# A change to a kernel

A Trainium2 kernel in raw Bass. Each change is traced through the code before it is run; then its result is given, and at the end why.

## The inputs

The reference program's inputs, by name, type and shape:

~~~text
x: float32 [4, 256, 256]
ctx_1024: float32 [4, 4096, 256]
mask_Bx1xSxS2_if1: int32 [4, 1, 256, 4096]
L0_xattn_Wv: float32 [16, 16]
L0_xattn_Wk: float32 [16, 16]
L0_xattn_Wq: float32 [16, 16]
L0_xattn_Wo: float32 [256, 256]
L0_xattn_bo: float32 [256]
L0_attn_Wq: float32 [256, 256]
L0_attn_bq: float32 [256]
L0_attn_Wk: float32 [256, 256]
L0_attn_bk: float32 [256]
L0_attn_Wv: float32 [256, 256]
L0_attn_bv: float32 [256]
L0_attn_Wo: float32 [256, 256]
L0_attn_bo: float32 [256]
L0_ffn_Wg: float32 [256, 8]
L0_ffn_We: float32 [256, 256]
L0_ffn_be: float32 [256]
L1_xattn_w_q: float32 [256, 256]
L1_xattn_w_k: float32 [256, 256]
L1_xattn_w_v: float32 [256, 256]
L1_attn_norm_w: float32 [256]
L1_attn_norm_b: float32 [256]
L1_attn_fwd_in_proj_w: float32 [512, 128]
L1_attn_fwd_conv_w: float32 [256, 1, 4]
L1_attn_fwd_conv_b: float32 [256]
L1_attn_fwd_x_proj_w: float32 [40, 256]
L1_attn_fwd_dt_proj_w: float32 [256, 8]
L1_attn_fwd_dt_proj_b: float32 [256]
L1_attn_fwd_A_log: float32 [256, 16]
L1_attn_fwd_D: float32 [256]
L1_attn_fwd_out_proj_w: float32 [128, 256]
L1_attn_bwd_in_proj_w: float32 [512, 128]
L1_attn_bwd_conv_w: float32 [256, 1, 4]
L1_attn_bwd_conv_b: float32 [256]
L1_attn_bwd_x_proj_w: float32 [40, 256]
L1_attn_bwd_dt_proj_w: float32 [256, 8]
L1_attn_bwd_dt_proj_b: float32 [256]
L1_attn_bwd_A_log: float32 [256, 16]
L1_attn_bwd_D: float32 [256]
L1_attn_bwd_out_proj_w: float32 [128, 256]
L1_ffn_tile_sigs: float32 [8, 256]
L1_ffn_W: float32 [8, 256, 256]
L1_ffn_b: float32 [8, 256]
~~~

## The kernel

This version passes the check below. Parts that the changes do not touch are left out, as marked.

~~~python
import math
from contextlib import ExitStack
import concourse.bass as bass
from concourse import mybir
ALU = mybir.AluOpType
ACT = mybir.ActivationFunctionType
AX = mybir.AxisListType
F32 = mybir.dt.float32
BF16 = mybir.dt.bfloat16
I32 = mybir.dt.int32
U32 = mybir.dt.uint32
P = 128
B, S, E, SK = 4, 256, 256, 4096
H, D = 16, 16
# ... lines 15 to 24 left out
EX = 8
# ... lines 26 to 57 left out
FIRST_P = -(H + LEAD)
CROSS_PER = 4
GROUPS = H // HG
# ... lines 61 to 64 left out
CTX_CHUNKS = SK // 512
CTX_UNITS = T * CTX_CHUNKS
CTX_SLOT = [46 * 4 + 1, 55 * 4, 64 * 4, 73 * 4]
CTX_TURN = CTX_UNITS + 2
CHUNKS_HELD = 3
DUE = {
    "ao": [(19, 1), (35, 1), (49, 1), (65, 2)], "out": [(19, 3), (35, 3), (49, 3), (66, 3)],
    "xm": [(21, 1), (37, 1), (51, 3), (67, 2)], "logits": [(23, 3), (39, 3), (52, 3), (68, 3)],
    "h": [(24, 3), (40, 3), (53, 3), (69, 3)], "place": [(27, 3), (43, 3), (55, 3), (70, 3)],
    "xc": [(32, 1), (44, 3), (56, 3), (72, 0)], "q": [(36, 1), (48, 1), (57, 1), (72, 2)],
# ... lines 75 to 81 stand in the diff
FIRST_KT = 8
INTRO = {4: 1, 6: 2, 8: 3}
MASK_LAG = 4
MASK_PIECES = B * S * SK // (P * MASK_PIECE) // B
SMALLEST, LARGEST = 1.0e-12, 1.0e12
def cross_it(p, slot):
    m = CROSS_PER * (p - FIRST_P) + slot
    return m if m < CROSS_ITS else None
def unit_bank(unit):
    return (0, 2, 5)[unit % 3] if unit < RING_UNITS else 2 * (unit % 2)
def last_user(unit):
    if unit < RING_UNITS + 2:
        return unit - 3
    return unit - 2
def due(name, p, slot):
    return [b for b in range(B) if DUE[name][b] == (p, slot)]
def due_after(name, p):
    return [b for b in range(B) if DUE[name][b][0] == p - 1 and DUE[name][b][1] == 3]
def due_before(name, p, slot):
    return due(name, p, slot - 1) if slot else due(name, p - 1, CROSS_PER - 1)
def ctx_unit(p, slot, first=0):
    for b in range(B):
        i = CROSS_PER * p + slot - first - CTX_SLOT[b]
        if 0 <= i < CTX_UNITS:
            return b, i % T, i // T
    return None
def pass_start(i):
    return SSM_P[i // 2] + i % 2 * (N_HALF // 2)
def passes(offset, p):
    return [i for i in range(2 * B) if pass_start(i) + offset == p]
def place_of(n):
    return n % 3 if n < N_HALF else (3, 2, 0, 1)[n % 4]
def place_left_by(n):
    return n - 3 if n < N_HALF else n - 4
def halves(offset, p, odd):
# ... lines 117 to 122 stand in the diff
        VW = HG * VP + 32 - VP
        bounds = [0, SK, 2 * SK]
        for width in (KT * HG * D, KT * VW, KT * VW, HG * 2 * S, HG * 2 * S, GROUPS * B * S, MASK_PIECE, MASK_PIECE):
# ... lines 126 to 149 left out
        decay = [cut(arena, start, 4, S) for start in (3072, 15360)]
        w3 = cut(arena, 16384, C, EX, E)
# ... lines 152 to 174 left out
        du4 = [cut(early, 6662 + 1024 * i, 4, S) for i in range(2)]
        dt4 = [cut(late, start, 4, S) for start in (0, 3072)]
        bc = [cut(late, 1024 + 512 * i, 2, S) for i in range(BC_HELD)]
        hc = [cut(late, 4096 + 1024 * i, 4, S) for i in range(3)]
# ... lines 179 to 233 left out
        xmT = sb("xmT", [P, C, S])
# ... lines 235 to 244 left out
        place = sb("place", [P, T, EX])
# ... lines 246 to 293 left out
        ao_ready, sums_made, sums_taken = sem("ao_ready"), sem("sums_made"), sem("sums_taken")
# ... lines 295 to 299 left out
        c_turned, c_pT, c_pv, o_ready = sem("c_turned"), sem("c_pT"), sem("c_pv"), sem("o_ready")
        ssm_loaded, a_exp, a_ready, ssm_zeroed, ssm_consts = sem("ssm_loaded"), sem("a_exp"), sem("a_ready"), sem("ssm_zeroed"), sem("ssm_consts")
        xs_ready, xs2_ready, cv_ready, u_ready, xcd_ready = sem("xs_ready"), sem("xs2_ready"), sem("cv_ready"), sem("u_ready"), sem("xcd_ready")
        rows_stored, bc_loaded, act_step, l_ready, dt_ready = sem("rows_stored"), [sem(f"bc_loaded{i}") for i in range(BC_HELD)], sem("act_step"), sem("l_ready"), sem("dt_ready")
        du_ready, wide_stored, wide_loaded, y_started = sem("du_ready"), sem("wide_stored"), [sem(f"wide_loaded{i}") for i in range(2)], sem("y_started")
        decay_ready, scanned, hc_ready, summed, gated = sem("decay_ready"), sem("scanned"), sem("hc_ready"), sem("summed"), sem("gated")
        ffn_loaded, fx_ready, foh_ready = sem("ffn_loaded"), sem("fx_ready"), sem("foh_ready")
        y_made, y_used, stored = sem("y_made"), sem("y_used"), sem("stored")
        gen = {n: sem(f"gen_{n}") for n in ("scores", "copied", "taken", "shifted", "exp", "value_placed", "pv", "acc", "turned", "turn", "heads", "step")}
        gen_dma = [{n: sem(f"gen_{n}{b}") for n in ("key_loaded", "value_loaded", "top_stored", "top_loaded")} for b in range(B)]
        gen_left, gen_cleared = [sem(f"gen_left{b}") for b in range(B)], [sem(f"gen_cleared{b}") for b in range(B)]
        slots = ps[:, 0:HG, :]
        acc, S_, T_, M_ = ps[:, 4, 0:S], ps[:, 5, :], ps[:, 6, :], ps[:, 7, :]
# ... lines 313 to 319 stand in the diff
        misc, branch = {}, {}
        block = ctx.enter_context(nc.Block())
        @block.tensor
        def _(pe):
# ... lines 324 to 326 left out
            def cross_scores(m):
# ... lines 328 to 330 left out
                elif kk == 0:
# ... lines 332 to 336 left out
                for i in range(2):
                    unit = 2 * m + i
                    if last_user(unit) >= 0:
                        pe.wait_ge(exp_done, last_user(unit) + 1)
                    first = unit_bank(unit)
                    for u in range(2):
                        k0 = (2 * kk + u) * P
                        for j in (2 * i, 2 * i + 1):
                            rows = slice(32 * j, 32 * j + 32)
                            mm = pe.matmul(ps[:, first + j - 2 * i, u * S:(u + 1) * S], kx[n % 2][rows, k0:k0 + P], qpad[rows, n % GROUPS, b * S:(b + 1) * S],
# ... lines 347 to 398 left out
            def general_batch(b, m):
# ... lines 400 to 416 left out
                for g in range(GROUPS):
# ... lines 418 to 423 left out
                    if g:
                        pe.wait_ge(s_["turn"], g)
# ... lines 426 to 435 left out
                pe.wait_ge(s_["turn"], GROUPS)
# ... lines 437 to 486 left out
            def turn_pm(p):
                pe.wait_ge(pm_ready, p + 1)
                pe.wait_ge(sums_taken, p)
# ... lines 490 to 560 left out
            def ctx_scores(b, t, m):
                n, chunk = b * CTX_UNITS + m * T + t, b * CTX_CHUNKS + m
                if n == b * CTX_UNITS:
                    pe.wait_ge(misc_taken, misc["q", b] + 1)
                    pe.wait_ge(c_pT, b * CTX_UNITS)
# ... lines 566 to 572 left out
            def ctx_turn(b, t, w):
                n = b * CTX_UNITS + w * T + t
                pe.wait_ge(c_exp, b * CTX_CHUNKS + w // 2 * T + t + 1)
                pe.wait_ge(c_copied, (b + 1) * CTX_UNITS)
                if n >= 2:
                    pe.wait_ge(c_pT, n - 1)
# ... lines 579 to 582 left out
            def ctx_products(b, t, w):
# ... lines 584 to 588 left out
                pe.wait_ge(c_pT, n + 1)
# ... lines 590 to 630 left out
            def add_states(i, h):
                n = i * N_HALF + h
                pe.wait_ge(hc_ready, n + 1)
                k = h // QUADS
                for j in range(4):
                    mm = pe.matmul(y_of(i)[32 * j:32 * j + 32, k * S:(k + 1) * S], fold4[:], hc[place_of(n)][:, j], start=False, stop=(h == N_HALF - 1), skip_group_check=True)
# ... lines 637 to 645 left out
            def ffn_logits(b):
# ... lines 647 to 649 left out
                for t in range(T):
                    for c in range(C):
                        mm = pe.matmul(M_[:, t * EX:(t + 1) * EX], xmT[:, c, t * P:(t + 1) * P], sig[:, c, :], start=(c == 0), stop=(c == C - 1))
# ... lines 653 to 662 left out
                for t in range(T):
                    mm = pe.matmul(M_[:, t * E:(t + 1) * E], ohT[0:EX, t * P:(t + 1) * P], fbias[0:EX, :], start=True, stop=True)
                mm.then_inc(misc_made, 1)
# ... lines 666 to 675 stand in the diff
            pe.matmul(ps[:, 5, 0:2 * P], wqd, wkd.rearrange("p c s -> p (c s)"), start=True, stop=True).then_inc(fold_made, 1)
            pe.wait_ge(ident_ready, 1)
            pe.wait_ge(x0_ready, 1)
            for c in range(C):
                for t in range(T):
                    mm = pe.transpose(ps[:, 7, c * S + t * P:c * S + (t + 1) * P], xn[:, t, c * P:(c + 1) * P], ident[:])
# ... lines 682 to 684 left out
            def first_queries(groups):
                for g in groups:
                    pe.matmul(ps[:, 4 + g, 0:S], Mpad[:, g % 2, :], xnT[:, g // 2, :], start=True, stop=True).then_inc(q_made, 1)
            first_queries(range(1))
            for p in range(FIRST_P, LAST_P):
                done = p - 1
                for slot in range(CROSS_PER):
# ... lines 692 to 698 left out
                    elif cross_it(p, slot - 1) == CROSS_ITS - 1 or (slot == 0 and cross_it(p - 1, CROSS_PER - 1) == CROSS_ITS - 1):
                        cross_products(CROSS_ITS - 1)
                    unit = ctx_unit(p, slot)
                    if unit is not None:
                        ctx_scores(*unit)
                    unit = ctx_unit(p, slot, CTX_TURN)
                    if unit is not None:
                        ctx_turn(*unit)
                    unit = ctx_unit(p, slot, CTX_TURN + 1)
                    if unit is not None:
                        ctx_products(*unit)
                    h, d = (p + LEAD) // H, (p + LEAD) % H
# ... lines 711 to 730 left out
                    if slot == 1:
                        if 0 <= p + 1 < B * H and (p + 1) % H:
# ... lines 733 to 738 left out
                    if slot == 2:
                        if 0 <= done < B * H:
# ... lines 741 to 743 left out
                    if slot == 3:
                        n = (p - FIRST_P) // CROSS_PER - 1
                        if (p - FIRST_P) % CROSS_PER == 0 and 0 <= n < B * GROUPS and n % GROUPS < GROUPS - 1:
# ... lines 747 to 753 left out
                        if 0 <= p < B * H:
                            b, q = p // H, p % H
# ... lines 756 to 770 left out
                    for b in due("place", p, slot):
# ... lines 772 to 777 left out
                    for b in due("o", p, slot):
                        pe.wait_ge(o_ready, T * (b + 1))
                        turn_rows("o", b, o)
# ... lines 781 to 789 stand in the diff
                            turn_xs(b)
                        for i in passes(-4, p):
                            make_xz("z", i)
                        for i in passes(-3, p):
                            make_xd(i)
                        for i, half in halves(1, p, 0):
                            add_states(i, half)
                    if slot == 2:
                        for i in passes(-2, p):
# ... lines 799 to 808 stand in the diff
                            make_xz("xc", i)
                        for i in passes(-3, p):
                            make_dt(i)
# ... lines 812 to 818 stand in the diff
        def _(sp):
            x = a["x"].rearrange("b (t p) d -> b p t d", p=P)
            def load_group(n):
# ... lines 822 to 888 left out
            def load_states(i, half):
# ... lines 890 to 892 left out
                if n >= BC_HELD:
                    sp.wait_ge(hc_ready, n - BC_HELD + 1)
                elif n == 0:
                    sp.wait_ge(s_made, B * H)
                elif n == 2:
                    sp.wait_ge(pm_ready, B * H)
                part = rows[i].rearrange("(w q n) s -> q n w s", w=2, q=QUADS)[q]
                for c in range(4):
                    sp.dma_start(bc[n % BC_HELD][32 * c:32 * c + 32], part[c].partition_broadcast(32)).then_inc(bc_loaded[n % BC_HELD], 16)
# ... lines 902 to 906 left out
            def load_wide(i, k):
                if k == 0:
                    sp.wait_ge(wide_stored, 32 * (i + 1))
                if i:
                    sp.wait_ge(hc_ready, (i - 1) * N_HALF + (k + 1) * QUADS)
                elif k == 0:
                    sp.wait_ge(s_made, B * H)
                else:
                    sp.wait_ge(pm_ready, B * H)
                for w, tile in ((0, dt4[k]), (1, du4[k])):
# ... lines 917 to 933 left out
            for c in range(C):
                sp.dma_start(w3[:, c], a["w3"][:, c * P:(c + 1) * P, :].rearrange("x p n -> p x n")).then_inc(ffn_loaded, 16)
            for p in range(CTX_SLOT[0] // CROSS_PER, LAST_P):
                for slot in range(CROSS_PER):
                    for b in range(B):
                        i = CROSS_PER * p + slot - CTX_SLOT[b] - T
                        if i % T == 0 and 0 <= i < CTX_UNITS and b * CTX_CHUNKS + i // T + CHUNKS_HELD < B * CTX_CHUNKS:
                            load_keys(b * CTX_CHUNKS + i // T + CHUNKS_HELD)
                        i -= CTX_TURN + 1
                        if i % T == 0 and 0 <= i < CTX_UNITS and b * CTX_CHUNKS + i // T + CHUNKS_HELD < B * CTX_CHUNKS:
# ... lines 944 to 953 left out
                        for i in passes(0, p):
                            load_wide(i, 1)
                    if slot >= 2:
# ... lines 957 to 963 stand in the diff
        @block.gpsimd
        def _(pool):
            step = Chain(pool, pool_step)
            def root(k):
                pool.wait_ge(var_ready, k + 1)
                pool.tensor_tensor(rstd[:], ve[:], mhalf[:], ALU.pow).then_inc(rstd_ready, 1)
# ... lines 970 to 977 left out
            def add_bias0(b):
                pool.wait_ge(wo_loaded, 32)
                pool.wait_ge(x0_ready, b + 1)
                pool.tensor_tensor(X[:, b * T:(b + 1) * T], X[:, b * T:(b + 1) * T], bo0[:].unsqueeze(1).to_broadcast([P, T, E]), ALU.add).then_inc(bo0_added, 1)
# ... lines 982 to 984 left out
            def find_bad(b):
                pool.wait_ge(mask_checked, MASK_PIECES * (b + 1))
                step(pool.tensor_tensor(mfold[:, 0:4], mzero[:, b, 0:4], mzero[:, b, 4:8], ALU.add))
                step(pool.tensor_tensor(mfold[:, 0:2], mfold[:, 0:2], mfold[:, 2:4], ALU.add))
                step(pool.tensor_tensor(mfold[:, 4:5], mfold[:, 0:1], mfold[:, 1:2], ALU.add))
                step(pool.tensor_scalar(mfold[:, 5:6], mfold[:, 4:5], 0.5, None, ALU.is_lt))
                pool.wait_ge(checked, b + 1)
                step(pool.tensor_tensor(mfold[:, 6:7], mfold[:, 5:6], least[:], ALU.mult))
                pool.tensor_scalar(bad[:], mfold[:, 6:7], -1.0, 1.0, ALU.mult, ALU.add).then_inc(bad_ready, 1)
            def general_batch(b):
                s_ = {**gen, **gen_dma[b]}
                keep4 = gkeep[:].unsqueeze(1).to_broadcast([P, HG, S])
                neg4 = gneg[:].unsqueeze(1).to_broadcast([P, HG, S])
                flat = lambda tile: tile[:].rearrange("p j q -> p (j q)")
# ... lines 999 to 1007 left out
                def masked(it, steps):
                    n = it * 8 + steps
                    pool.tensor_scalar(gneg[:], gm[:], 0.0, None, ALU.is_equal).then_inc(s_["step"], 1)
                    pool.wait_ge(s_["step"], n + 1)
                    pool.sem_inc(passed, 1)
                    pool.tensor_scalar(gkeep[:], gneg[:], -1.0, 1.0, ALU.mult, ALU.add).then_inc(s_["step"], 1)
                    pool.wait_ge(s_["step"], n + 2)
                    pool.sem_inc(passed, 1)
                    pool.tensor_scalar(gneg[:], gneg[:], NEG, None, ALU.mult).then_inc(s_["step"], 1)
                    pool.wait_ge(s_["step"], n + 3)
                    pool.wait_ge(s_["copied"], it + 1)
                    pool.tensor_tensor(gs[:], gs[:], keep4, ALU.mult).then_inc(s_["step"], 1)
                    pool.wait_ge(s_["step"], n + 4)
                    pool.tensor_tensor(gs[:], gs[:], neg4, ALU.add).then_inc(s_["step"], 1)
                    pool.wait_ge(s_["step"], n + 5)
                    pool.sem_inc(passed, 1)
                for g in range(GROUPS):
                    first = 2 * g * KT
                    extra = 5 * g
                    def largest(k, it):
                        load_keys(g, k, it)
                        masked(it, extra)
                        pool.partition_all_reduce(flat(gM), flat(gs), P, bass.bass_isa.ReduceOp.max).then_inc(s_["step"], 1)
                        pool.wait_ge(s_["step"], it * 8 + extra + 6)
                        pool.dma_start(tops[bass.ds(k, 1), :], flat(gM)[0:1, :]).then_inc(s_["top_stored"], 16)
                        pool.wait_ge(s_["top_stored"], (k + (g * KT + 1)) * 16)
                        pool.sem_inc(s_["step"], 2)
# ... lines 1035 to 1039 left out
                    for i in range(P // KT):
                        pool.dma_start(flat(gM)[i * KT:(i + 1) * KT, :], tops).then_inc(s_["top_loaded"], 16)
                    pool.wait_ge(s_["top_loaded"], (g + 1) * (P // KT) * 16)
                    pool.partition_all_reduce(flat(gM), flat(gM), P, bass.bass_isa.ReduceOp.max).then_inc(s_["step"], 1)
# ... lines 1044 to 1054 left out
                        pool.sem_inc(s_["step"], 3)
# ... lines 1056 to 1059 left out
                    pool.wait_ge(s_["turn"], g + 1)
                    n = (first + 2 * KT) * 8 + extra + 1
                    pool.tensor_tensor(gone[:], gturn[:, :, :, D], gone_m[:], ALU.pow).then_inc(s_["step"], 1)
                    pool.wait_ge(s_["step"], n + 1)
                    pool.sem_inc(passed, 1)
                    pool.tensor_tensor(heads[:, :, g * HG * D:(g + 1) * HG * D].rearrange("p t (j d) -> p t j d", d=D), gturn[:, :, :, 0:D],
                                       gone[:].unsqueeze(3).to_broadcast([P, T, HG, D]), ALU.mult).then_inc(s_["heads"], 1)
                    pool.sem_inc(s_["step"], 3)
# ... lines 1068 to 1072 left out
            def keep_top(p):
                i = p % 2
                pool.wait_ge(picked, PICKS * (p + 1))
                if p:
                    pool.wait_ge(pm_turned, p)
                pool.tensor_scalar(pm[:], work[:, i], LOW, None, ALU.is_equal).then_inc(sel_ready, 1)
# ... lines 1079 to 1084 stand in the diff
            pool.wait_ge(pool_step, 2)
            pool.affine_select(out=ident[:], in_=ident[:], compare_op=ALU.not_equal, fill=1.0, base=0,
                               pattern=[[-1, P]], channel_multiplier=1).then_inc(ident_ready, 1)
            pool.memset(kx[0][:, FIRST_KT * P:], 0.0).then_inc(kx_zeroed, 1)
            root(0)
# ... lines 1090 to 1107 left out
            roots = [B]
            for p in range(FIRST_P, LAST_P):
                h, d = (p + LEAD) // H, (p + LEAD) % H
# ... lines 1111 to 1115 left out
                if p - FIRST_P + 1 in INTRO:
                    root(INTRO[p - FIRST_P + 1])
                if 0 <= p - 1 < B * H:
# ... lines 1119 to 1130 left out
                n = (p - FIRST_P) // CROSS_PER + 1
                if (p - FIRST_P) % CROSS_PER == 1 and n < B * GROUPS:
                    place_values(n)
                if ending and d == 2:
                    root(roots[0])
                    roots[0] += 1
                    pool.wait_ge(xn_ready, h + 1)
                    pool.tensor_tensor(X[:, h * T:(h + 1) * T], X[:, h * T:(h + 1) * T], bo[:].unsqueeze(1).to_broadcast([P, T, E]), ALU.add).then_inc(bo_added, 1)
                for b in due_after("out", p):
                    root(roots[0])
                    roots[0] += 1
                for b in due_after("logits", p):
                    if b < B - 1:
                        pool.wait_ge(oh_ready, b + 1)
                        total = ohsum[:, b + 1, :]
                        step(pool.tensor_tensor(total, oh[:, T * b, :], oh[:, T * b + 1, :], ALU.add))
                        if b:
# ... lines 1148 to 1155 stand in the diff
                    step(pool.tensor_tensor(fold4[:], ident[:, 0:32], ident[:, 32:64], ALU.add))
                    step(pool.tensor_tensor(fold4[:], fold4[:], ident[:, 64:96], ALU.add))
                    step(pool.tensor_tensor(fold4[:], fold4[:], ident[:, 96:128], ALU.add))
# ... lines 1159 to 1165 left out
                for b in batches(-6, p):
                    root(roots[0])
                    root(roots[0] + 1)
                    roots[0] += 2
                    pool.wait_ge(xs_ready, b + 1)
                    pool.wait_ge(ssm_loaded, SSM_LOADS)
                    step(pool.tensor_tensor(xs, xs, nw.unsqueeze(1).to_broadcast([P, T, E]), ALU.mult))
                    pool.tensor_tensor(xs, xs, nb.unsqueeze(1).to_broadcast([P, T, E]), ALU.add).then_inc(xs2_ready, 1)
# ... lines 1174 to 1180 stand in the diff
        def _(act):
            def cross_exp(m):
                if m >= 2:
                    act.wait_ge(pv_done, m - 1)
                for i in range(2):
                    act.wait_ge(scores_made, 2 * m + i + 1)
                    first = unit_bank(2 * m + i)
                    act.activation(probs[m % 2][:, 2 * i:2 * i + 2], ps[:, first:first + 2, :], ACT.Exp, scale=1.0 / 16.0).then_inc(exp_done, 1)
# ... lines 1189 to 1221 left out
            def take_sums(p):
# ... lines 1223 to 1226 left out
                act.copy(sums[:, :, j, :], T_[:, 0:T * VP].rearrange("p (t v) -> p t v", t=T)).then_inc(sums_taken, 1)
            def general_batch(b):
# ... lines 1229 to 1235 left out
                for g in range(GROUPS):
# ... lines 1237 to 1255 left out
                    act.copy(gturn[:].rearrange("p t j v -> p (t j v)"), M_[:, 0:S]).then_inc(s_["turn"], 1)
                act.sem_inc(gen_left[b], 1)
                act.wait_ge(gen_cleared[b], 1)
            def ctx_copy(b, t, m):
                n = b * CTX_UNITS + m * T + t
                act.wait_ge(c_scores, n + 1)
                if b:
                    act.wait_ge(c_turned, b * CTX_UNITS)
# ... lines 1264 to 1270 left out
            def ctx_pT(b, t, w):
# ... lines 1272 to 1275 left out
                act.copy(cpT[:, n % 2], c_bank(n)).then_inc(c_pT, 1)
# ... lines 1277 to 1306 left out
            def decays(i, half):
# ... lines 1308 to 1313 left out
                if n >= 2:
                    act.wait_ge(scanned, n - 1)
# ... lines 1316 to 1324 left out
            act.copy(Mpad[:].rearrange("p c s -> p (c s)"), ps[:, 5, 0:2 * P]).then_inc(fold_copied, 1)
            act.wait_ge(x0_turned, 1)
            act.copy(flat_c(xnT), ps[:, 7, :]).then_inc(x0_copied, 1)
            act.wait_ge(q_made, 1)
            act.copy(qpad[:, 0, 0:S], ps[:, 4, 0:S]).then_inc(q_first, 1)
            for p in range(FIRST_P, LAST_P):
# ... lines 1331 to 1335 left out
                for slot in range(CROSS_PER):
                    m = cross_it(p, slot)
                    unit = ctx_unit(p, slot, 1)
                    if unit is not None:
                        ctx_copy(*unit)
                    unit = ctx_unit(p, slot, CTX_TURN + 1)
# ... lines 1342 to 1367 left out
                    if slot == 1:
                        if 0 <= done < B * H:
# ... lines 1370 to 1374 left out
                    if slot == 2:
                        if 0 <= p + 1 < B * H and (p + 1) % H:
# ... lines 1377 to 1380 left out
                    if slot == 3:
# ... lines 1382 to 1384 left out
                        elif ending and d == 2:
                            take_scores(p + 1)
                        elif 0 <= done < B * H:
# ... lines 1388 to 1391 left out
                    for b in taken("xm"):
                        take_misc(flat_c(xmT), M_, "xm", b)
# ... lines 1394 to 1399 left out
                    if slot == 0:
                        if p == SSM_P[0] - 6:
# ... lines 1402 to 1408 left out
                            make_log(i)
                        for i in passes(0, p):
                            decays(i, 0)
# ... lines 1412 to 1420 stand in the diff
                            gates(b)
                        for b in batches(-5, p):
                            take_misc(flat_c(xT), M_, "xs", b)
                        for i in passes(-3, p):
                            take_xd(i)
                        for i, half in halves(-1, p, 0):
                            if half:
                                decays(i, half)
# ... lines 1429 to 1437 left out
        def _(dve):
            count = [0]
            def step(ins):
                count[0] += 1
                ins.then_inc(dve_step, 1)
                dve.wait_ge(dve_step, count[0])
            def normalise(k, x, out):
# ... lines 1445 to 1447 left out
                dve.tensor_scalar(ve[:], mv[:, :, 1], EPS, None, ALU.add).then_inc(var_ready, 1)
                dve.wait_ge(rstd_ready, k + 1)
                step(dve.tensor_scalar(out[:, 0], x[:, 0], mv[:, 0, 0:1], rstd[:, 0:1], ALU.subtract, ALU.mult))
                return dve.tensor_scalar(out[:, 1], x[:, 1], mv[:, 1, 0:1], rstd[:, 1:2], ALU.subtract, ALU.mult)
            def check_mask(i):
# ... lines 1453 to 1455 left out
                dve.tensor_scalar(mjunk[:], mstage[i % 2], 0.0, 0.0, ALU.is_equal, ALU.add, accum_out=mzero[:, i // MASK_PIECES, i % MASK_PIECES:i % MASK_PIECES + 1]).then_inc(mask_checked, 1)
            def divide(b, g):
# ... lines 1458 to 1460 left out
                dve.tensor_tensor(heads[:, :, g * HG * D:(g + 1) * HG * D].rearrange("p t (j d) -> p t j d", d=D), turned[:, :, :, 0:D],
                                  recip[:, :, g * HG:(g + 1) * HG].unsqueeze(3).to_broadcast([P, T, HG, D]), ALU.mult).then_inc(misc_taken, 1)
            def check(b):
                r = recip[:].rearrange("p t h -> p (t h)")
                step(dve.tensor_scalar(chk[:], r, SMALLEST, None, ALU.is_ge))
                step(dve.scalar_tensor_tensor(out=chk[:], in0=r, scalar=LARGEST, in1=chk[:], op0=ALU.is_le, op1=ALU.mult))
                dve.tensor_reduce(least[:], chk[:], AX.X, ALU.min).then_inc(checked, 1)
            def add(b, name):
                x = X[:, b * T:(b + 1) * T].rearrange("p t e -> p (t e)")
                dve.wait_ge(misc_made, misc[name, b] + 1)
                dve.tensor_tensor(x, x, M_, ALU.add).then_inc(misc_taken, 1)
                dve.wait_ge(misc_taken, misc[name, b] + 1)
            def add_v(b):
                dve.wait_ge(misc_made, misc["v", b] + 1)
                dve.tensor_tensor(v[:, b % 2 * T:(b % 2 + 1) * T, :, 0:D], M_.rearrange("p (t h d) -> p t h d", t=T, d=D),
                                  bv[:].rearrange("p (h d) -> p h d", d=D).unsqueeze(1).to_broadcast([P, T, H, D]), ALU.add).then_inc(misc_taken, 1)
            def divide_self(p):
                b, g, j = where(p)
                dve.wait_ge(sums_taken, p + 1)
                step(dve.reciprocal(srecip[:], sums[:, :, :, D]))
                dve.tensor_tensor(ao[:, :, g * HG * D:(g + 1) * HG * D].rearrange("p t (j d) -> p t j d", d=D), sums[:, :, :, 0:D],
                                  srecip[:].unsqueeze(3).to_broadcast([P, T, HG, D]), ALU.mult).then_inc(ao_ready, 1)
            def choose(b):
# ... lines 1484 to 1493 left out
                dve.tensor_scalar(lmax[:], best[:, :, 0], -1.0, None, ALU.mult).then_inc(lmax_ready, 1)
            def add_bias(b):
                dve.wait_ge(misc_made, misc["h", b] + 1)
                dve.tensor_tensor(hb[:], M_.rearrange("p (t e) -> p t e", t=T), be[:].unsqueeze(1).to_broadcast([P, T, E]), ALU.add).then_inc(misc_taken, 1)
            def add_expert(b):
                dve.wait_ge(den_ready, T * (b + 1))
                step(dve.reciprocal(gate[:], den[:]))
                dve.wait_ge(misc_made, misc["place", b] + 1)
                dve.tensor_tensor(place[:], M_[:, 0:T * EX].rearrange("p (t e) -> p t e", t=T), oh[:, T * b:T * (b + 1)], ALU.mult).then_inc(misc_taken, 1)
                dve.wait_ge(misc_taken, misc["place", b] + 1)
# ... lines 1504 to 1506 left out
                for t in range(T):
                    x = X[:, T * b + t]
                    step(dve.scalar_tensor_tensor(out=x, in0=hb[:, t], scalar=keep[:, t:t + 1], in1=x, op0=ALU.mult, op1=ALU.add))
            def ctx_max(b, t, m):
                dve.wait_ge(c_copied, b * CTX_UNITS + 2 * T * m + t + 3)
                dve.reduce_max(mx[:, t, m:m + 1], sc[:, t, m * 1024:(m + 1) * 1024], AX.X).then_inc(c_max, 1)
            def ctx_top(b):
                dve.wait_ge(c_max, (b + 1) * CTX_CHUNKS)
                step(dve.tensor_reduce(cmax[:], mx[:], AX.X, ALU.max))
                dve.tensor_scalar(cmax[:], cmax[:], -1.0 / 16.0, None, ALU.mult).then_inc(c_nmax, 1)
            def ctx_divide(b):
                dve.wait_ge(c_exp, (b + 1) * CTX_CHUNKS)
                step(dve.tensor_reduce(crecip[:], cden[:], AX.X, ALU.add))
                step(dve.reciprocal(crecip[:], crecip[:]))
                dve.wait_ge(c_pv, (b + 1) * CTX_UNITS)
                for t in range(T):
                    dve.tensor_scalar(o[:, t], c_acc[t], crecip[:, t:t + 1], None, ALU.mult).then_inc(o_ready, 1)
            def ssm_norms(b):
# ... lines 1525 to 1527 left out
                dve.tensor_tensor(x, x, xs, ALU.add).then_inc(dve_step, 1)
# ... lines 1529 to 1531 left out
            def convolve(i):
# ... lines 1533 to 1535 left out
                for k in range(C):
                    tap = lambda n: xcp[:, k, n:n + S]
                    step(dve.tensor_scalar(cvv[:, k, :], tap(TAPS - 1), cw[:, d, k, TAPS - 1:TAPS], cb[:, d, k:k + 1], ALU.mult, ALU.add))
                    for n in range(TAPS - 1):
                        ins = dve.scalar_tensor_tensor(out=cvv[:, k, :], in0=tap(n), scalar=cw[:, d, k, n:n + 1], in1=cvv[:, k, :], op0=ALU.mult, op1=ALU.add)
# ... lines 1541 to 1543 left out
            def add_log(i):
                dve.wait_ge(l_ready, i + 1)
                dve.scalar_tensor_tensor(out=dt, in0=cvv, scalar=0.0, in1=dt, op0=ALU.max, op1=ALU.add).then_inc(dt_ready, 1)
# ... lines 1547 to 1549 left out
                dve.tensor_tensor(du, dt, xcs, ALU.mult).then_inc(du_ready, 1)
            def half_states(i, half):
                n, k = i * N_HALF + half, half // QUADS
                if n == 0:
                    dve.wait_ge(pm_ready, B * H)
                if n == 1:
                    dve.wait_ge(sums_made, B * H)
                if half % QUADS == 0:
                    dve.wait_ge(wide_loaded[k], 128 * (i + 1))
# ... lines 1559 to 1574 stand in the diff
                dve.wait_ge(summed, N_HALF * (i + 1))
                part = gx[:, d] if d == 0 else gx[:, d, :, ::-1]
                dve.tensor_tensor(part, y_of(i).rearrange("p (c s) -> p c s", c=C), sz[i % 3], ALU.mult).then_inc(gated, 1)
# ... lines 1578 to 1589 left out
            def ffn_start(b):
                x = X[:, b * T:(b + 1) * T].rearrange("p t e -> p (t e)")
                dve.wait_ge(misc_made, misc["fb", b] + 1)
                dve.tensor_tensor(yb.rearrange("p t e -> p (t e)"), x, M_, ALU.add).then_inc(misc_taken, 1)
                dve.wait_ge(misc_taken, misc["fb", b] + 1)
            def ffn_add(b, n):
                t, pair, unit = n // (EX // 2), n % (EX // 2), b * EX + n
                dve.wait_ge(y_made, unit + 1)
                y = yb[:, t]
                step(dve.scalar_tensor_tensor(out=y, in0=y_pair(unit)[:, 0], scalar=foh[:, t, 2 * pair:2 * pair + 1], in1=y, op0=ALU.mult, op1=ALU.add))
                out_y = X[:, b * T + t] if pair == EX // 2 - 1 else y
                dve.scalar_tensor_tensor(out=out_y, in0=y_pair(unit)[:, 1], scalar=foh[:, t, 2 * pair + 1:2 * pair + 2], in1=y, op0=ALU.mult, op1=ALU.add).then_inc(y_used, 1)
                dve.wait_ge(y_used, unit + 1)
            def between(p, turn):
                h, d = (p + LEAD) // H, (p + LEAD) % H
                ending = 0 <= h < B and p + LEAD >= 0
                b = INTRO.get(p - FIRST_P)
                if turn == 4 and p - FIRST_P + 1 in INTRO:
                    normalise_x0(INTRO[p - FIRST_P + 1])
                if b and turn == 0:
                    take_dve(xnT[:].rearrange("p c s -> p (c s)"), M_, "x0", b)
                if b and turn in (1, 3):
                    c = turn // 2
                    take_dve(qpad[:, 2 * c:2 * c + 2, b * S:(b + 1) * S], M_.rearrange("p (g s) -> p g s", g=2), "q0", b, c)
                if turn == 5 and p - FIRST_P == 5:
                    take_dve(W2[:].rearrange("p c n -> p (c n)"), M_, "W2")
                if turn == 5 and p - FIRST_P == 7:
                    take_dve(G[:].rearrange("p c n -> p (c n)"), M_, "G")
                if turn == 1:
                    for i in passes(5, p):
                        gate_pass(i)
                    n = (p - 1 - FIRST_P) // CROSS_PER - 1
                    if (p - 1 - FIRST_P) % CROSS_PER == 0 and 0 <= n < B * GROUPS and n % GROUPS < GROUPS - 1:
                        divide(n // GROUPS, n % GROUPS)
                    if p - 1 >= 0 and (p - 1) // H < B and (p - 1) % H == 0:
                        add_v((p - 1) // H)
                    if 0 <= p - 2 < B * H and (p - 2) % HG == HG - 1:
                        divide_self(p - 2)
                    for b in due_after("out", p):
                        dve.wait_ge(bo_added, b + 1)
                        add(b, "out")
                        normalise(norms[0], X[:, b * T:(b + 1) * T], xm).then_inc(xm_ready, 1)
                        norms[0] += 1
                    for b in due_after("logits", p):
                        choose(b)
                    for b in due_after("h", p):
                        if b < B - 1:
                            add_bias(b)
                    for b in due_after("place", p):
# ... lines 1639 to 1642 left out
                    for b in due_after("octx", p):
                        add(b, "octx")
                    if p == SSM_P[0] - 5:
                        dve.wait_ge(a_exp, 1)
                        dve.tensor_scalar(A, A, -1.0, None, ALU.mult).then_inc(a_ready, 1)
                    for b in batches(-6, p):
                        ssm_norms(b)
                if turn == 2 and 0 <= p - FIRST_P - MASK_LAG < B * MASK_PIECES:
                    check_mask(p - FIRST_P - MASK_LAG)
                for b in range(B):
                    after = 2 * (CROSS_PER * p - CTX_SLOT[b]) + turn
# ... lines 1654 to 1656 left out
                for b in range(B):
                    after = 2 * (CROSS_PER * p - CTX_SLOT[b]) + turn
                    if after == 4 * CTX_CHUNKS:
                        ctx_max(b, 0, 3)
                        ctx_max(b, 1, 3)
# ... lines 1662 to 1668 stand in the diff
                    for i, half in halves(0, p, 0):
                        half_states(i, half)
                    for b in due_after("h", p):
                        if b == B - 1:
                            add_bias(b)
                    for b in due_after("place", p):
                        if b == B - 1:
                            add_expert(b)
                            normalise(norms[0], X[:, b * T:(b + 1) * T], xc).then_inc(xc_ready, 1)
                            norms[0] += 1
# ... lines 1679 to 1687 stand in the diff
                        convolve(i)
                if turn == 5:
                    for i, half in halves(0, p, 1):
                        half_states(i, half)
# ... lines 1692 to 1697 stand in the diff
                    divide(h, GROUPS - 1)
                    dve.wait_ge(misc_taken, misc["acc", h, GROUPS - 1] + 1)
                    check(h)
                if turn == 0 and ending and d == 2:
                    dve.wait_ge(bo0_added, h + 1)
                    add(h, "projected")
                    normalise(norms[0], X[:, h * T:(h + 1) * T], xn).then_inc(xn_ready, 1)
                    norms[0] += 1
            def select(p):
# ... lines 1707 to 1713 left out
                for turn in range(TOPK // 8):
                    between(p, turn)
                    n = base + 4 * turn
                    for t in range(T):
                        if turn:
                            dve.wait_ge(picked, n - T + t + 1)
                        dve.max(top[:, t, turn], s[:, i, t] if turn == 0 else work[:, i, t]).then_inc(picked, 1)
                    for t in range(T):
                        dve.wait_ge(picked, n + t + 1)
                        dve.match_replace(work[:, i, t], top[:, t, turn], s[:, i, t] if turn == 0 else work[:, i, t], LOW).then_inc(picked, 1)
# ... lines 1724 to 1732 left out
            for g in range(1, GROUPS):
                dve.wait_ge(q_made, g + 1)
                dve.tensor_copy(qpad[:, g, 0:S], ps[:, 4 + g, 0:S]).then_inc(q_copied, 1)
            dve.memset(v[:], 1.0).then_inc(dve_step, 1)
            count[0] += 1
            for p in range(FIRST_P, LAST_P):
                if 0 <= p < B * H:
                    select(p)
                else:
                    for turn in range(TOPK // 8):
                        between(p, turn)
def program(nc, a, out, tops, rows, wide):
    with ExitStack() as ctx:
        X = ctx.enter_context(nc.sbuf_tensor("X", [P, ROWS, E], F32))
        ident = ctx.enter_context(nc.sbuf_tensor("ident", [P, P], F32))
        ps = ctx.enter_context(nc.psum_tensor("ps", [P, 8, 512], F32))
# ... lines 1749 to 1801 left out
~~~

## The check

Each version is built for the chip and then run in the instruction-level simulator with its race detector on. The run must end, and the outputs must be finite and agree with the reference within bounds. A version can fail by a data race, a semaphore race, a deadlock, NaN or inf, wrong values, a read of memory that it has not written, or a refusal by the build. The simulator fills memory that was never written with NaN and refuses most reads of bytes that still belong to an earlier tile.

## Change 1, to the kernel above

~~~diff
--- before.py
+++ after.py
@@ -75,7 +75,9 @@
     "o": [(55, 2), (64, 1), (73, 1), (82, 1)], "octx": [(57, 3), (64, 3), (73, 3), (82, 3)],
 }
 SSM_P = [64, 72, 80, 89]
+FFN_P = [72, 76, 80, 89]
 N_HALF = N_STATE // 2
+FIRST_DRIVEN = 2
 QUADS = N_STATE // 4
 BC_HELD = 4
 MASK_PIECE = 1024
@@ -117,6 +119,8 @@
     return [(i, 2 * (p - offset - pass_start(i)) + odd) for i in range(2 * B) if 0 <= p - offset - pass_start(i) < N_HALF // 2]
 def batches(offset, p):
     return [b for b in range(B) if SSM_P[b] + offset == p]
+def ffn_batches(offset, p):
+    return [b for b in range(B) if FFN_P[b] + offset == p]
 def attention(nc, a, X, ps, ident, tops, rows, wide, out):
     ctx, sb, sem = scope(nc, "attn")
     with ctx:
@@ -313,7 +317,8 @@
         c_bank = lambda n: ps[:, n % 2, :]
         c_acc = [ps[:, 4, 0:E], ps[:, 4, E:2 * E]]
         y_of = lambda i: ps[:, 2 + i % 2, :]
-        y_pair = lambda n: ps[:, 5 + n % 2, :].rearrange("p (e n) -> p e n", e=2)
+        y_pair = lambda n: ps[:, n % 2, :].rearrange("p (e n) -> p e n", e=2)
+        drive = ps[:, 5:7, :].rearrange("p i n -> p (i n)")
         SSM_LOADS, FFN_LOADS = 16 * 11, 16 * 4
         where = lambda p: (p // H, p % H // HG, p % HG)
         PICKS = 4 * (TOPK // 8)
@@ -666,10 +671,12 @@
             def ffn_products(b, n):
                 t, pair, unit = n // (EX // 2), n % (EX // 2), b * EX + n
                 pe.wait_ge(ffn_loaded, FFN_LOADS)
+                if unit == 0:
+                    pe.wait_ge(c_pT, B * CTX_UNITS)
                 if unit >= 2:
                     pe.wait_ge(y_used, unit - 1)
                 for c in range(C):
-                    mm = pe.matmul(ps[:, 5 + unit % 2, :], xmT[:, c, t * P:(t + 1) * P], w3[:, c, 2 * pair:2 * pair + 2, :].rearrange("p e n -> p (e n)"),
+                    mm = pe.matmul(ps[:, unit % 2, :], xmT[:, c, t * P:(t + 1) * P], w3[:, c, 2 * pair:2 * pair + 2, :].rearrange("p e n -> p (e n)"),
                                    start=(c == 0), stop=(c == C - 1))
                 mm.then_inc(y_made, 1)
             pe.wait_ge(fold_loaded, 32)
@@ -781,9 +788,9 @@
                     for b in due("octx", p, slot):
                         project_o(b)
                     if slot == 0:
-                        for b in batches(11, p):
+                        for b in ffn_batches(11, p):
                             ffn_logits(b)
-                        for b in batches(12, p):
+                        for b in ffn_batches(12, p):
                             ffn_bias(b)
                     if slot == 1:
                         for b in batches(-5, p):
@@ -799,10 +806,10 @@
                             start_y(i)
                         for b in batches(9, p):
                             project_ssm(b)
-                        for b in batches(10, p):
+                        for b in ffn_batches(10, p):
                             pe.wait_ge(fx_ready, b + 1)
                             turn_rows("fx", b, xm)
-                        for b in batches(11, p):
+                        for b in ffn_batches(11, p):
                             turn_choice(b)
                     if slot == 3:
                         for i in passes(-5, p):
@@ -812,7 +819,7 @@
                         for i, half in halves(1, p, 1):
                             add_states(i, half)
                     for b in range(B):
-                        n = CROSS_PER * (p - SSM_P[b] - 12) + slot - 1
+                        n = CROSS_PER * (p - FFN_P[b] - 12) + slot - 1
                         if 0 <= n < EX:
                             ffn_products(b, n)
         @block.sync
@@ -957,7 +964,7 @@
                         for i, half in halves(-2, p, slot % 2):
                             load_states(i, half)
                     if slot == 0:
-                        for b in batches(15, p):
+                        for b in ffn_batches(15, p):
                             sp.wait_ge(y_used, EX * (b + 1))
                             sp.dma_start(out[b].rearrange("(t p) d -> p t d", p=P), X[:, b * T:(b + 1) * T, :]).then_inc(stored, 16)
             sp.wait_ge(stored, 16 * B)
@@ -1079,6 +1086,13 @@
                 pool.wait_ge(sel_ready, p + 1)
                 pool.wait_ge(e_ready, T * (p + 1))
                 pool.tensor_tensor(pm[:], pm[:], e[:, i], ALU.mult).then_inc(pm_ready, 1)
+            def weigh_states(i, half):
+                n = i * N_HALF + half
+                if n < FIRST_DRIVEN:
+                    return
+                states = hc[place_of(n)]
+                pool.wait_ge(scanned, n + 1)
+                pool.tensor_tensor(states, states, bc[n % BC_HELD][:, 1].unsqueeze(1).to_broadcast([P, 4, S]), ALU.mult).then_inc(hc_ready, 1)
             pool.memset(kx[0][:, 0:FIRST_KT * P], 0.0).then_inc(kx_zeroed, 1)
             pool.memset(mhalf[:], -0.5).then_inc(pool_step, 1)
             pool.memset(ident[:], 0.0).then_inc(pool_step, 1)
@@ -1148,8 +1162,9 @@
                             step(pool.tensor_tensor(total, total, ohsum[:, b, :], ALU.add))
                         pool.sem_inc(ohsum_ready, 1)
                 for b in due_after("place", p):
-                    root(roots[0])
-                    roots[0] += 1
+                    if b < B - 1:
+                        root(roots[0])
+                        roots[0] += 1
                 if p == CTX_SLOT[0] // CROSS_PER + 3:
                     for i in range(2):
                         pool.memset(decay[i], 0.0).then_inc(ssm_zeroed, 1)
@@ -1174,7 +1189,15 @@
                 if p == SSM_P[0] - 4:
                     pool.wait_ge(misc_taken, misc["qk", B - 1, GROUPS - 1] + 1)
                     pool.memset(xcp[:, :, 0:TAPS - 1], 0.0).then_inc(ssm_zeroed, 1)
-                for b in batches(9, p):
+                for i, half in halves(0, p, 0):
+                    weigh_states(i, half)
+                for b in due_after("place", p):
+                    if b == B - 1:
+                        root(roots[0])
+                        roots[0] += 1
+                for i, half in halves(0, p, 1):
+                    weigh_states(i, half)
+                for b in ffn_batches(9, p):
                     root(roots[0])
                     roots[0] += 1
         @block.scalar
@@ -1412,9 +1435,9 @@
                         for i, half in halves(0, p, 1):
                             decays(i, half)
                     if slot == 3:
-                        for b in batches(10, p):
+                        for b in ffn_batches(10, p):
                             take_misc(flat_c(xmT), M_, "fx", b)
-                        for b in batches(11, p):
+                        for b in ffn_batches(11, p):
                             take_misc(ohT[0:EX, :], M_[0:EX, 0:T * P], "fo", b)
                     if slot == 2:
                         for b in due_after("logits", p):
@@ -1559,16 +1582,23 @@
                 states = hc[place_of(n)]
                 slot_b, slot_c = bc[n % BC_HELD][:, 0], bc[n % BC_HELD][:, 1]
                 dve.wait_ge(bc_loaded[n % BC_HELD], 64 * (n // BC_HELD + 1))
+                flat = lambda tile: tile.rearrange("p j s -> p (j s)")
+                driven = n >= FIRST_DRIVEN
+                if n == FIRST_DRIVEN:
+                    dve.wait_ge(sums_taken, B * H)
+                elif driven:
+                    dve.wait_ge(scanned, n)
+                inputs = drive if driven else flat(states)
+                step(dve.tensor_tensor(inputs.rearrange("p (j s) -> p j s", j=4), slot_b.unsqueeze(1).to_broadcast([P, 4, S]), du4[k], ALU.mult))
                 if n == N_HALF:
                     dve.wait_ge(misc_made, misc["out", B - 1] + 1)
                 elif place_left_by(n) >= 0:
                     dve.wait_ge(summed, place_left_by(n) + 1)
-                step(dve.tensor_tensor(states, slot_b.unsqueeze(1).to_broadcast([P, 4, S]), du4[k], ALU.mult))
                 dve.wait_ge(decay_ready, n + 1)
-                flat = lambda tile: tile.rearrange("p j s -> p (j s)")
-                dve.tensor_tensor_scan(flat(states), flat(decay[n % 2]), flat(states), 0.0, ALU.mult, ALU.add).then_inc(scanned, 1)
-                dve.wait_ge(scanned, n + 1)
-                dve.tensor_tensor(states, states, slot_c.unsqueeze(1).to_broadcast([P, 4, S]), ALU.mult).then_inc(hc_ready, 1)
+                dve.tensor_tensor_scan(flat(states), flat(decay[n % 2]), inputs, 0.0, ALU.mult, ALU.add).then_inc(scanned, 1)
+                if not driven:
+                    dve.wait_ge(scanned, n + 1)
+                    dve.tensor_tensor(states, states, slot_c.unsqueeze(1).to_broadcast([P, 4, S]), ALU.mult).then_inc(hc_ready, 1)
             def gate_pass(i):
                 d = i % 2
                 dve.wait_ge(misc_taken, misc["z", "ssm", i] + 1)
@@ -1662,7 +1692,7 @@
                         ctx_top(b)
                     if after == 8 * CTX_CHUNKS + 6:
                         ctx_divide(b)
-                    n = 4 * (p - SSM_P[b] - 12) + turn // 2 - 2
+                    n = 4 * (p - FFN_P[b] - 12) + turn // 2 - 2
                     if turn % 2 == 1 and 0 <= n < EX:
                         ffn_add(b, n)
                 if turn == 2:
@@ -1679,9 +1709,9 @@
                 if turn == 3:
                     for i in passes(-2, p):
                         add_log(i)
-                    for b in batches(11, p):
+                    for b in ffn_batches(11, p):
                         choose_tile(b)
-                    for b in batches(12, p):
+                    for b in ffn_batches(12, p):
                         ffn_start(b)
                 if turn == 4:
                     for i in passes(-4, p):
@@ -1692,6 +1722,7 @@
                 if turn == 6:
                     for b in batches(9, p):
                         add(b, "sout")
+                    for b in ffn_batches(9, p):
                         normalise(norms[0], X[:, b * T:(b + 1) * T], xm).then_inc(fx_ready, 1)
                         norms[0] += 1
                 if turn == 5 and ending and d == 0:
~~~

### Trace

1. Hunks, in order.
   - `FFN_P = [72, 76, 80, 89]`, `FIRST_DRIVEN = 2` and `ffn_batches` are new names.
   - `y_pair` moves from PSUM banks 5 and 6 to 0 and 1. `drive` is banks 5 and 6 as 1024 fp32 columns.
   - `ffn_products` writes banks 0 and 1, and unit 0 waits `c_pT`.
   - The FFN stages on PE, SP, ACT and DVE move from `SSM_P` to `FFN_P`.
   - Pool gains `weigh_states` (hc, bc, `scanned`, `hc_ready`), and the last "place" root moves between its two calls. The FFN root uses `ffn_batches(9)`.
   - `half_states` writes its product to `drive` from n = 2, scans from there into `states`, and leaves the C product to Pool.
   - DVE turn 6 splits the "sout" add from the FFN norm.

2. Operand legality. The `drive` write is a VectorE tensor_tensor with two SBUF inputs and an fp32 PSUM output, `ps` being F32, so the 4-byte write rule is met. The scan reads `decay` from SBUF and `inputs` from PSUM, which is one PSUM tensor input; the Trainium skill's PSUM page allows VectorE at most one. `weigh_states` touches only `hc` and `bc`, both SBUF, so GpSimd never meets PSUM. Shapes: `drive` is [128, 1024], viewed as [128, 4, 256], equal to `du4[k]` and to the broadcast `slot_b`.

3. Are banks 5 and 6 free at n = 2 (p = 65, turn 2)? Bank 6 is `T_`, and `act.copy(sums..., T_...)` increments `sums_taken`; the new `dve.wait_ge(sums_taken, B * H)` closes it. Bank 5 is `S_`; its last scores feed `e`, and n = 0 waits `pm_ready` 64, which Pool raises after `e_ready`. Cross units use bank 5 only while `unit < RING_UNITS`, long before. Could an unseen xz, xd or dt product use these banks? The old FFN pairs occupied 5 and 6 from p = 76, beside `make_xd(5)` at p = 77, with only `ffn_loaded` and `y_used` waits. That version is clean, so those makers are elsewhere.

4. Reuse of `drive`. n = 3 waits `scanned` 3, which is scan 2's increment, before overwriting. The product goes through `step`, so the scan sees it finished. At n = 2 the previous scan used `states`, not `drive`. Middle n = 20: `scanned` 20 is scan 19. Last n = 63: `scanned` 63. WAR and RAW both hold.

5. Reuse of hc. The `summed` wait now follows the product. Does a product write a place too early? For n = 0 and 1 it goes to `states`, but `place_left_by` gives -3 and -2, so there was no wait to precede; `pm_ready` and `sums_made` still come first. From n = 2 the scan is the first write into `states`, after the wait where there is one. With N_HALF = 8 (four iterations per pass), n = 3 waits `summed` 1 and reuses place 0; n = 8 takes place 3 after `misc["out", B - 1]`; n = 9 takes place 2, left by 5; n = 12 takes place 3, left by 8. Pool's in-place product lies between scan n and PE's sum, ordered by `scanned` n + 1 and `hc_ready` n + 1.

6. bc, du4 and decay. Pool does not wait for `bc_loaded`, yet DVE did before the scan whose increment Pool awaits. SP reloads slot n % 4 after `hc_ready` n - 3, which from n = 6 is now Pool's last read and also implies the DVE product is over. `load_wide` waits `hc_ready`, hence scan, hence the du4 read. `decays` waits `scanned` n - 1, unchanged.

7. Can two engines' increments of `hc_ready` swap? DVE gives values 1 and 2; Pool gives 3 to 64. Pool's first waits `scanned` 3. On DVE the C product of n = 1 precedes drive 2, its `step` wait, and scan 2. VectorE is strict FIFO in the Trainium skill's TensorE page, and this code counts successive increments of one engine without gaps (`exp_done`). Value 2 is therefore there before `scanned` 3. PE's wait for 2 is met only by n = 1, with Pool's third increment behind it.

8. Pool order against DVE. Pool at p does: roots, batches(-6), even weigh, root of place 3, odd weigh, FFN root. DVE does: turn 1 norms, even half at turn 2, then `add_expert(3)` and its norm, odd half at turn 5, FFN norm at turn 6. At p = 71 the orders agree. Norm indices agree too: FFN roots fall at 81, 85, 89, 98 and batches(-6) at 58, 66, 74, 83. Does DVE wait on a weigh behind it? Even n at p needs `summed` of n - 3, weighed at p - 2 and summed by PE at p - 1; odd n needs one weighed at p - 3. No cycle.

9. Banks 0 and 1. ctx batch 3 starts at slot 292, and its last turn is near slot 292 + 18 + 15 = 325, p = 81. FFN unit 0 is p = 84, slot 1. `pe.wait_ge(c_pT, B * CTX_UNITS)` covers every ACT copy out of `c_bank`. The increments lie behind no FFN product, so this cannot hang. `y_of` uses 2 and 3, and `c_acc` bank 4. Units from 2 on wait `y_used`.

10. FFN spacing is now four iterations for b = 0, 1, 2. Batch 0: norm 81, fx 82, logits and choice 83, bias 84, units 0 to 7 from p = 84 slot 1 to p = 86 slot 0. Batch 1 turns fx at p = 86 slot 2, and ACT writes `xmT` at slot 3. Is unit 7's read finished? PE issues the turn after it, and the TensorE page says MATMULs start and complete in program order, so `misc_made` of the turn follows it. `ffn_add` n = 7 falls at p = 86 turn 3; `choose_tile(1)` rewrites `foh` at p = 87 turn 3, and `ffn_start(1)` rewrites `yb` at p = 88. The output DMA of batch 0 waits `y_used` 8 at p = 87.

11. misc order. Batch 0 now sits at 82 to 84, exactly batch 1's old places. Batch 1 at 86 meets xd(6) slot 1, fx slot 2, dt(6) slot 3; the passing code had that pattern at p = 90 with i = 7. ACT takes xd in slot 2 and fx in slot 3, matching PE. At 88, bias slot 0 precedes xc(7) slot 3, with `ffn_start` between at turn 3. No taker is reversed.

12. X contents. At p = 81 DVE adds "sout" for b = 1 and normalises b = 0, whose add was at 73. For b = 1 the gap is 81 to 85; b = 2 and 3 add, then normalise at once, and `add` waits its own `misc_taken`. "octx" for 0 and 1 lands at 58 and 65. Values are algebraically unchanged.

13. Weighing. No fault was found. The riskiest new access is the write of `drive` into banks 5 and 6 beside the ending self-attention, closed by `dve.wait_ge(sums_taken, B * H)` and `pm_ready`; next is the mixed-engine `hc_ready`, closed by `pool.wait_ge(scanned, n + 1)`. The left-out users of banks 5 and 6 keep some doubt. The forecast is a pass.

Verdict before the run: it passes the check (chance of passing: 80 in 100).

### Result

The version passed the check. It also gave the right result on a Trainium2 chip.

## Why change 1 passed

A near version failed with a data race:

~~~text
RaceCondition: Single-core race (core 0)
WRITE(ps) without proper synchronization with prior op READ(ps) which is DVE instruction #2404, but this WRITE is only synchronized with DVE instructions through #2403.
Prior Instruction I-23394 : DVE TensorScalarPtr wait:S[attn_decay_ready]>=3 out=[dt.float32@attn_late_set+6144:[[7232, 128], [1, 1024]]] in=[dt.float32@attn_arena_set+3072:[[25792, 128], [1, 1024]], 0, dt.float32@ps_set+2560:[[4096, 128], [1, 1024]]] op0=AluOpType.mult reverse0=False op1=AluOpType.add reverse1=False apply_transpose=False is_tensor_scalar_addr=False is_scalar_tensor_tensor=True is_tensor_tensor_scan=True negate_second_output=False  update:S[attn_scanned]++1
[cut]
~~~

From that version to this one:

~~~diff
--- before.py
+++ after.py
@@ -1587,4 +1587,6 @@
                 if n == FIRST_DRIVEN:
                     dve.wait_ge(sums_taken, B * H)
+                elif driven:
+                    dve.wait_ge(scanned, n)
                 inputs = drive if driven else flat(states)
                 step(dve.tensor_tensor(inputs.rearrange("p (j s) -> p j s", j=4), slot_b.unsqueeze(1).to_broadcast([P, 4, S]), du4[k], ALU.mult))
~~~

The scan now reads its input from `drive`, one PSUM area of banks 5 and 6 that every iteration from n = 2 rewrites. Pool took over the C product, so for these iterations DVE no longer meets the `dve.wait_ge(scanned, n + 1)` that stood before that product in the old kernel. Something else must order the next `drive` write after the previous scan's read. `elif driven:` with `dve.wait_ge(scanned, n)` does it: n = 3 waits for 3, the increment of scan 2, and n = 63 waits for 63.

The near version lacks exactly those two lines. Its message names the prior READ as a DVE `is_tensor_tensor_scan=True` with `attn_decay_ready]>=3`, so n = 2. Its PSUM input starts at 2560 = 5 × 512, bank 5, and runs 1024 columns: `drive`. The unnamed WRITE is likely the n = 3 product. DVE was known finished only through #2403, one instruction before the scan, #2404.

The deciding rule is the message's: queue order on DVE does not order a write after an earlier read there. The Trainium skill's VectorE page measures the read-after-write case as unsafe without a semaphore; it does not measure this write-after-read. Whether the near version goes wrong on the chip is not run.

The trace in hindsight. The forecast was right. Step 4 decided it: `scanned` 3 before n = 3 overwrites `drive`, though step 13 ranked another access riskier. Step 3, "`make_xd(5)` at p = 77": pass 4 starts at 80, so that is `make_xd(4)`; `make_xd(5)` is at 81. Step 8, "odd n needs one weighed at p - 3": n = 3 at p = 65 needs n = 0, from p = 64, so p - 1 within the first pass; from n = 8 it is n - 4, at p - 2 (earlier across the gap before 89). Its even case, `summed` of n - 3, holds only below n = 8: n = 8 waits `misc_made` instead, and from n = 10 it is n - 4, still at p - 2 except for n = 48 and 50, where the gap makes it p - 3. No cycle follows. Step 3's freedom of banks 5 and 6 rested on left-out lines, and step 7's completion order on a queue rule and usage; the run left both without a race.

To carry over. When a change gives successive VectorE instructions one shared scratch area and moves the following consumer to another engine, check that the next write still waits on the semaphore of the previous read, because the removed consumer may have carried that wait.
